# A change to a kernel

A Trainium2 kernel in Tile for eight cores. Each change is traced through the code before it is run; then its result is given, and at the end why.

## The inputs

From the reference program:

~~~python
kernel_name = 'mk_hybrid_d1_jaxref_r8_1b6fe1'
~~~

The reference program's inputs, by name, type and shape, before any split over the cores:

~~~text
L0_attn_a_hidden_states: bfloat16 [8, 256, 256]
L0_attn_a_q_a_w: bfloat16 [192, 256]
L0_attn_a_q_a_ln_w: bfloat16 [192]
L0_attn_a_q_a_ln_b: bfloat16 [192]
L0_attn_a_q_b_w: bfloat16 [2048, 192]
L0_attn_a_q_rope_w: bfloat16 [1024, 192]
L0_attn_a_kv_a_w: bfloat16 [128, 256]
L0_attn_a_kv_a_ln_w: bfloat16 [64]
L0_attn_a_kv_a_ln_b: bfloat16 [64]
L0_attn_a_kv_b_w: bfloat16 [4096, 64]
L0_attn_a_o_w: bfloat16 [256, 2048]
L0_attn_b_W_in: bfloat16 [1024, 256]
L0_attn_b_conv_w: bfloat16 [512, 512]
L0_attn_b_W_x: bfloat16 [160, 512]
L0_attn_b_W_dt: bfloat16 [512, 128]
L0_attn_b_b_dt: bfloat16 [512]
L0_attn_b_D: bfloat16 [512]
L0_attn_b_W_out: bfloat16 [256, 512]
L0_ffn_gate_cp: bfloat16 [2033]
L0_ffn_up_cp: bfloat16 [2033]
L0_ffn_down_cp: bfloat16 [2033]
~~~

## The kernel

This version passes the check below.

~~~python
import math
import ml_dtypes
import numpy as np
import concourse.bass as bass
from concourse import mybir
from concourse.masks import make_identity
F32 = mybir.dt.float32
BF = mybir.dt.bfloat16
AF = mybir.ActivationFunctionType
ALU = mybir.AluOpType
NCORES = 8
NT = 8
NS = 5
N_CP = 2033
N_SAMPLES = 262144
EPS = 1e-5
SCALE = 1.0 / math.sqrt(192.0)
ALLAX = ("core_a", "core_b", "hbm")
def input_shard_spec():
    return {
        "L0_attn_a_hidden_states": (ALLAX, None, None),
        "L0_attn_a_q_b_w": (ALLAX, None),
        "L0_attn_a_q_rope_w": (ALLAX, None),
        "L0_attn_a_kv_b_w": (ALLAX, None),
        "L0_attn_a_o_w": (None, ALLAX),
        "L0_attn_b_W_in": (None, "hbm"),
        "L0_attn_b_conv_w": (("core_a", "core_b"), None),
        "L0_attn_b_D": (("core_a", "core_b"),),
        "L0_attn_b_W_out": (ALLAX, None),
    }
def _spline_table():
    t = np.linspace(0.0, N_CP - 1.0, N_SAMPLES, dtype=np.float64)
    i = np.clip(np.floor(t).astype(np.int64), 0, N_CP - 2)
    f = (t - i).astype(np.float32).astype(np.float64)
    f2, f3 = f * f, f * f * f
    w = [0.5 * (-f + 2 * f2 - f3), 0.5 * (2 - 5 * f2 + 3 * f3), 0.5 * (f + 4 * f2 - 3 * f3), 0.5 * (-f2 + f3)]
    n = np.arange(N_SAMPLES)
    row, col = n // 256, n % 256
    core, p, half, col = row // 128, row % 128, col // 128, col % 128
    taps = np.stack([np.clip(i + k - 1, 0, N_CP - 1) - (254 * core + 2 * p - 3) for k in range(4)])
    low = np.clip(taps.min(0).reshape(NCORES, 128, 2, 128).min(-1), 0, NT - NS)
    beta = np.zeros((NCORES, 128, 2, NS, 128), np.float64)
    for k in range(4):
        tap = taps[k] - low[core, p, half]
        assert tap.min() >= 0 and tap.max() < NS
        np.add.at(beta, (core, p, half, tap, col), w[k])
    mask = (low[..., None] == np.arange(4)).astype(np.float64)
    bf = ml_dtypes.bfloat16
    return beta.reshape(NCORES * 128, 2 * NS * 128).astype(bf), mask.reshape(NCORES * 128, 8).astype(bf)
def _rope_tables():
    inv = 1.0 / 10000.0 ** (np.arange(0, 64, 2, dtype=np.float32) / 64)
    fr = np.outer(np.arange(256, dtype=np.float32), inv)
    emb = np.concatenate([fr, fr], -1)
    cos, sin = np.cos(emb), np.sin(emb)
    sgn = np.concatenate([-np.ones(32), np.ones(32)])
    ssin = sin * sgn
    cq = np.concatenate([cos.T, cos.T], 0)
    sq = np.concatenate([ssin.T, ssin.T], 0)
    ck = np.concatenate([cos[:128], cos[128:]], 1)
    sk = np.concatenate([ssin[:128], ssin[128:]], 1)
    bf = ml_dtypes.bfloat16
    return np.concatenate([cq, sq], 1).astype(bf), np.concatenate([ck, sk], 1).astype(bf)
class _Op:
    def __init__(self, eng, dur, fn, deps, bank, frees, prio):
        self.eng, self.dur, self.fn, self.deps, self.bank, self.frees, self.prio = eng, dur, fn, deps, bank, frees, prio
        self.end = self.val = self.held = None
class _Plan:
    def __init__(self, banks, fill, weight=0.0):
        self.ops, self.free, self.banks, self.fill, self.weight = [], {}, {k: 0.0 for k in banks}, fill, weight
    def op(self, eng, dur, fn, *deps, bank=False, frees=None, prio=0, ahead=0.0):
        one = isinstance(eng, str)
        o = _Op((eng,) if one else eng, (dur,) if one else dur, (fn,) if one else fn, deps, bank, frees, prio)
        o.ahead = ahead
        self.ops.append(o)
        return o
    def start(self, o):
        t = 0.0
        for d in o.deps:
            if isinstance(d, tuple):
                if d[0].end is None:
                    return None
                t = max(t, d[0].end + d[1])
            else:
                t = max(t, d)
        if o.bank:
            if not self.banks:
                return None
            t = max(t, min(self.banks.values()))
        k = min(range(len(o.eng)), key=lambda i: max(t, self.free.get(o.eng[i], 0.0)) + o.dur[i])
        return max(t, self.free.get(o.eng[k], 0.0)), k
    def run(self):
        while self.ops:
            _, _, i, t, k = min((s[0] - o.ahead + self.weight * o.prio, o.prio, i, *s) for i, o in enumerate(self.ops) for s in (self.start(o),) if s)
            o = self.ops.pop(i)
            eng, fn = o.eng[k], o.fn[k]
            gap = t - self.free.get("T", 0.0)
            if eng == "T" and self.fill and gap > 0.3:
                idle = [k for k, f in self.banks.items() if f <= self.free.get("T", 0.0)]
                if len(idle) > 1:
                    self.fill(idle[-1], int(gap * 3.4))
            if o.bank:
                o.held = min(self.banks, key=self.banks.get)
                del self.banks[o.held]
                o.val = fn(o.held)
            else:
                o.val = fn()
            o.end = t + o.dur[k]
            self.free[eng] = o.end
            if o.frees is not None:
                self.banks[o.frees.held] = o.end + 0.15
def kernel(tc, ins, outs):
    nc = tc.nc
    I = {k.replace("L0_", ""): v for k, v in ins.items()}
    out = outs[0]
    V, S, G, T = nc.vector, nc.scalar, nc.gpsimd, nc.tensor
    ENG = mybir.EngineType
    beta_np, shift_np = _spline_table()
    beta_d = nc.inline_tensor(beta_np, name="beta_tab")
    shift_d = nc.inline_tensor(shift_np, name="shift_tab")
    rq_np, rk_np = _rope_tables()
    ropeq_d = nc.inline_tensor(rq_np, name="ropeq_tab")
    ropek_d = nc.inline_tensor(rk_np, name="ropek_tab")
    zero_d = nc.inline_tensor(np.zeros((4, 15), ml_dtypes.bfloat16), name="zero_tab")
    cpd = nc.dram_tensor("cp_pad", [3 * 2048 + 15], BF)
    with tc.sbuf_pool(name="wp", bufs=1) as W, tc.sbuf_pool(name="wk", bufs=2) as K, \
            tc.psum_pool(name="ps", bufs=1) as PS, tc.manual_schedule():
        def st(shape, dt, name):
            return W.tile(shape, dt, name=name)
        def bank(i, dt=F32):
            return PS.tile([128, 512] if dt == F32 else [128, 1024], dt, name="b%d" % i, tag="b%d" % i, bufs=1)
        rs_ = st([96, 2, 256], BF, "rs")
        ra = st([96, 8, 512], BF, "ra")
        qs = st([96, 2, 128], BF, "qs")
        qa = st([96, 8, 256], BF, "qa")
        vs = st([128, 256], BF, "vs")
        va = st([128, 8, 256], BF, "va")
        fs = st([128, 768], BF, "fs")
        fa = st([128, 8, 768], BF, "fa")
        bs = st([128, 384], BF, "bs")
        ba = st([128, 8, 384], BF, "ba")
        os_ = st([128, 2, 256], BF, "os")
        oa = [st([128, 8, 256], BF, "oa%d" % b) for b in range(2)]
        x = st([128, 2, 256], BF, "x")
        qbw = st([128, 2, 192], BF, "qbw")
        kvbw = st([128, 4, 64], BF, "kvbw")
        qrw = st([128, 192], BF, "qrw")
        qaw = st([96, 2, 256], BF, "qaw")
        kvaw = st([128, 256], BF, "kvaw")
        ropek = st([128, 256], BF, "ropek")
        ow = st([128, 2, 256], BF, "ow")
        qlw = st([96, 2], BF, "qlw")
        qlb = st([96, 2], BF, "qlb")
        klw = st([128, 1], BF, "klw")
        klb = st([128, 1], BF, "klb")
        cw = st([128, 3, NT], BF, "cw")
        shift = st([128, 2, 4], BF, "shift")
        beta = st([128, 2, NS, 128], BF, "beta")
        wix = st([128, 4, 128], BF, "wix")
        wiz = st([128, 128], BF, "wiz")
        cvw = st([128, 512], BF, "cvw")
        wo = st([32, 512], BF, "wo")
        dvec = st([128, 1], BF, "dvec")
        ropeq = st([128, 512], BF, "ropeq")
        nc.sync.dma_start(out=x[:], in_=I["attn_a_hidden_states"][0].rearrange("(b p) h -> p b h", p=128))
        nc.sync.dma_start(out=qrw[:], in_=I["attn_a_q_rope_w"][:, :])
        nc.sync.dma_start(out=qbw[:], in_=I["attn_a_q_b_w"].rearrange("(h d) l -> d h l", d=128))
        nc.sync.dma_start(out=kvbw[:], in_=I["attn_a_kv_b_w"].rearrange("(h d) l -> d h l", d=128))
        nc.sync.dma_start(out=qaw[:], in_=I["attn_a_q_a_w"].rearrange("(c p) h -> p c h", p=96))
        nc.sync.dma_start(out=kvaw[:], in_=I["attn_a_kv_a_w"][:, :])
        with nc.allow_non_contiguous_dma(reason="per-partition norm vectors"):
            nc.sync.dma_start(out=qlw[:], in_=I["attn_a_q_a_ln_w"].rearrange("(c p) -> p c", p=96))
            nc.sync.dma_start(out=qlb[:], in_=I["attn_a_q_a_ln_b"].rearrange("(c p) -> p c", p=96))
        pid = nc.sync.partition_id()
        nc.sync.dma_start(out=ropek[:], in_=ropek_d[:, :])
        nc.sync.dma_start(out=ow[:], in_=I["attn_a_o_w"].rearrange("(c p) d -> p c d", p=128))
        ident = st([128, 128], BF, "ident")
        make_identity(nc, ident[:])
        for m, nm in enumerate(("ffn_gate_cp", "ffn_up_cp", "ffn_down_cp")):
            G.dma_start(out=cpd[15 + 2048 * m:15 + 2048 * m + N_CP].rearrange("(o n) -> o n", o=1), in_=I[nm].rearrange("(o n) -> o n", o=1))
        G.dma_start(out=bass.AP(cpd, 0, [[2048, 4], [1, 15]]), in_=zero_d[:, :])
        nc.sync.dma_start(out=shift[:], in_=shift_d[bass.ds(pid * 128, 128), :].rearrange("p (b s) -> p b s", b=2))
        nc.sync.dma_start(out=cw[:], in_=bass.AP(cpd, pid * 254 + 12, [[2, 128], [2048, 3], [1, NT]]))
        nc.sync.dma_start(out=ropeq[:], in_=ropeq_d[:, :])
        nc.sync.dma_start(out=beta[:], in_=beta_d[bass.ds(pid * 128, 128), :].rearrange("p (b j h) -> p b j h", b=2, j=NS))
        nc.sync.dma_start(out=cvw[:], in_=I["attn_b_conv_w"][:, :])
        nc.sync.dma_start(out=wiz[:], in_=I["attn_b_W_in"][bass.ds((pid // 2) * 128 + 512, 128), :])
        nc.sync.dma_start(out=wix[:], in_=I["attn_b_W_in"][0:512, :].rearrange("(c p) h -> p c h", p=128))
        mhalf = st([128, 1], F32, "mhalf")
        V.memset(mhalf[:], -0.5)
        epst = st([128, 1], F32, "epst")
        V.memset(epst[:], EPS)
        ones = st([128, 1], F32, "ones")
        V.memset(ones[:], 1.0)
        kle = st([128, 4], F32, "kle")
        klc = st([128, 2], F32, "klc")
        V.memset(kle[:, 0:1], 1.0)
        V.memset(kle[:, 1:2], 0.0)
        V.memset(kle[:, 2:3], 1.0)
        V.memset(kle[:, 3:4], 0.0)
        qlf = st([96, 4], F32, "qlf")
        warm = st([128, 1], F32, "warm")
        S.activation(warm[:], ones[:], AF.Sqrt, bias=epst[:])
        perm = st([128, 256], BF, "perm")
        for h in range(2):
            V.tensor_copy(perm[:, h * 64:h * 64 + 64], ident[:, (1 - h) * 64:(1 - h) * 64 + 64])
            for u in range(2):
                d0, s0 = 128 + h * 64 + u * 32, (1 - h) * 64 + (1 - u) * 32
                V.tensor_copy(perm[:, d0:d0 + 32], ident[:, s0:s0 + 32])
        def rstd_pow(mv):
            ve = K.tile([128, 1], F32, name="ve")
            V.tensor_scalar(ve[:], mv[:, 1:2], EPS, None, op0=ALU.add)
            rs = K.tile([128, 1], F32, name="rs")
            G.tensor_tensor(rs[:], ve[:], mhalf[:], op=ALU.pow)
            return rs
        def rstd_sqrt(mv, n):
            sd = K.tile([128, n], F32, name="sd%d" % n)
            S.activation(sd[:], mv[:, :, 1], AF.Sqrt, bias=epst[:])
            rs = K.tile([128, n], F32, name="rq%d" % n)
            V.reciprocal(rs[:], sd[:])
            return rs
        def stats(src, dst):
            s6 = K.tile([128, 6], F32, name="s6")
            V.bn_stats(s6[:], src)
            V.bn_aggr(dst, s6[:])
        with tc.collective(replica_groups=[list(range(NCORES))],
                           shared_outs=[qa[:], va[:], fa[:], ba[:], oa[0][:], oa[1][:], ra[:]], sems=7) as cc:
            def bcast(i, dst, src):
                inc = cc.remote_dma_broadcast_einops(dst, src, remote_sem=cc.sems[i], repeat="R p f -> S p R f")
                cc.wait_inc(cc.sems[i], inc, acquire=[dst])
            def busy(n):
                pz = bank(3)
                for _ in range(n):
                    T.matmul(pz[:], lhsT=ident[:], rhs=x[:].rearrange("p b h -> p (b h)"), start=True, stop=True)
            pr = bank(4, BF)
            for c in range(2):
                for k in range(2):
                    T.transpose(pr[0:96, c * 256 + k * 128:c * 256 + k * 128 + 128], qrw[:, c * 96:c * 96 + 96], perm[:, k * 128:k * 128 + 128])
            S.activation(rs_[:].rearrange("p c f -> p (c f)"), pr[0:96, 0:512], AF.Copy)
            bcast(6, ra[:], rs_[:].rearrange("p c f -> p (c f)"))
            mvx = st([128, 2, 2], F32, "mvx")
            rx = st([128, 2], F32, "rx")
            sx = st([128, 2], F32, "sx")
            for b in range(2):
                stats(x[:, b, :], mvx[:, b, :])
                S.activation(sx[:, b:b + 1], mvx[:, b, 1:2], AF.Sqrt, bias=epst[:])
            pa = bank(3)
            for c in range(2):
                for h in range(2):
                    T.matmul(pa[0:96, c * 128 + h * 64:c * 128 + h * 64 + 64], lhsT=qbw[:, h, c * 96:c * 96 + 96],
                             rhs=kvbw[:, 2 * h, :], start=True, stop=True)
            S.activation(qs[:].rearrange("p c f -> p (c f)"), pa[0:96, 0:256], AF.Copy)
            bcast(0, qa[:], qs[:].rearrange("p c f -> p (c f)"))
            G.dma_start(out=klw[0:64, :], in_=I["attn_a_kv_a_ln_w"].rearrange("(p o) -> p o", o=1))
            G.dma_start(out=klb[0:64, :], in_=I["attn_a_kv_a_ln_b"].rearrange("(p o) -> p o", o=1))
            G.dma_start(out=dvec[:], in_=I["attn_b_D"].rearrange("(p o) -> p o", o=1))
            G.dma_start(out=wo[:], in_=I["attn_b_W_out"][:, :])
            xn = st([128, 2, 256], BF, "xn")
            for b in range(2):
                V.reciprocal(rx[:, b:b + 1], sx[:, b:b + 1])
                V.tensor_scalar(xn[:, b, :], x[:, b, :], mvx[:, b, 0:1], rx[:, b:b + 1], op0=ALU.subtract, op1=ALU.mult)
            pw = bank(0, BF)
            wat = st([128, 2, 320], BF, "wat")
            for hb in range(2):
                for c in range(2):
                    T.transpose(pw[:, hb * 320 + c * 96:hb * 320 + c * 96 + 96], qaw[:, c, hb * 128:hb * 128 + 128], ident[0:96, 0:96])
                T.transpose(pw[:, hb * 320 + 192:hb * 320 + 320], kvaw[:, hb * 128:hb * 128 + 128], ident[:])
            S.activation(wat[:].rearrange("p a b -> p (a b)"), pw[:, 0:640], AF.Copy)
            xt = st([128, 2, 256], BF, "xt")
            for b in range(2):
                px = bank(5 + b, BF)
                for hb in range(2):
                    T.transpose(px[:, hb * 128:hb * 128 + 128], xn[:, b, hb * 128:hb * 128 + 128], ident[:])
                V.tensor_copy(xt[:, :, b * 128:b * 128 + 128], px[:, 0:256].rearrange("p (a s) -> p a s", a=2))
            qn = st([128, 2, 192], BF, "qn")
            kc = st([128, 2, 193], BF, "kc")
            V.memset(kc[:, :, 192:193], 1.0)
            V.tensor_copy(qlf[:, 0:2], qlw[:])
            V.tensor_copy(qlf[:, 2:4], qlb[:])
            mvq = st([128, 2, 2], F32, "mvq")
            mvk = st([128, 2, 2], F32, "mvk")
            plk = bank(2)
            plq = bank(1)
            plq1 = bank(4)
            for b in range(2):
                for hb in range(2):
                    T.matmul((plq, plq1)[b][:, 0:192], lhsT=xt[:, hb, b * 128:b * 128 + 128], rhs=wat[:, hb, 0:192], start=(hb == 0), stop=(hb == 1))
            for b in range(2):
                for hb in range(2):
                    T.matmul(plk[:, b * 128:b * 128 + 128], lhsT=xt[:, hb, b * 128:b * 128 + 128], rhs=wat[:, hb, 192:320], start=(hb == 0), stop=(hb == 1))
            busy(4)
            for b in range(2):
                stats((plq, plq1)[b][:, 0:192], mvq[:, b, :])
            sq = K.tile([128, 2], F32, name="sdq")
            S.activation(sq[:], mvq[:, :, 1], AF.Sqrt, bias=epst[:])
            for b in range(2):
                stats(plk[:, b * 128:b * 128 + 64], mvk[:, b, :])
            sk_ = K.tile([128, 2], F32, name="sdk")
            S.activation(sk_[:], mvk[:, :, 1], AF.Sqrt, bias=epst[:])
            rq = K.tile([128, 2], F32, name="rqq")
            V.reciprocal(rq[:], sq[:])
            nmq = K.tile([128, 1], F32, name="nmq")
            V.scalar_tensor_tensor(out=nmq[:], in0=mvq[:, 1, 0:1], scalar=-1.0, in1=rq[:, 1:2], op0=ALU.mult, op1=ALU.mult)
            S.activation(qn[:, 1, :], plq1[:, 0:192], AF.Identity, scale=rq[:, 1:2], bias=nmq[:])
            V.tensor_scalar(qn[:, 0, :], plq[:, 0:192], mvq[:, 0, 0:1], rq[:, 0:1], op0=ALU.subtract, op1=ALU.mult)
            pq = [bank(6, BF), bank(0, BF)]
            for b in (1, 0):
                for c in range(2):
                    T.transpose(pq[c][0:96, b * 128:b * 128 + 128], qn[:, b, c * 96:c * 96 + 96], ident[:])
            rk = K.tile([128, 2], F32, name="rqk")
            V.reciprocal(rk[:], sk_[:])
            nmk = K.tile([128, 2], F32, name="nmk")
            V.scalar_tensor_tensor(out=nmk[:], in0=mvk[:, :, 0], scalar=-1.0, in1=rk[:], op0=ALU.mult, op1=ALU.mult)
            for b in range(2):
                S.activation(kc[:, b, 128:192], plk[:, b * 128:b * 128 + 64], AF.Identity, scale=rk[:, b:b + 1], bias=nmk[:, b:b + 1])
            owt = st([128, 2, 256], BF, "owt")
            qt = st([96, 2, 256], BF, "qt")
            V.tensor_scalar(qt[:, 0, :], pq[0][0:96, 0:256], qlf[:, 0:1], qlf[:, 2:3], op0=ALU.mult, op1=ALU.add)
            S.activation(qt[:, 1, :], pq[1][0:96, 0:256], AF.Identity, scale=qlf[:, 1:2], bias=qlf[:, 3:4])
            S.activation(kc[:, :, 0:64], kc[:, :, 128:192], AF.Copy)
            S.activation(warm[:], ones[:], AF.Exp)
            busy(2)
            ck = ropek[:, 0:128].rearrange("p (b d) -> p b d", b=2)
            sk = ropek[:, 128:256].rearrange("p (b d) -> p b d", b=2)
            pkv = plk[:, 0:256].rearrange("p (b d) -> p b d", b=2)
            k1 = K.tile([128, 2, 64], BF, name="k1")
            k2 = K.tile([128, 2, 64], BF, name="k2")
            V.tensor_tensor(k1[:], pkv[:, :, 64:128], ck, op=ALU.mult)
            V.tensor_tensor(k2[:, :, 0:32], pkv[:, :, 96:128], sk[:, :, 0:32], op=ALU.mult)
            V.tensor_tensor(k2[:, :, 32:64], pkv[:, :, 64:96], sk[:, :, 32:64], op=ALU.mult)
            V.tensor_tensor(kc[:, :, 64:128], k1[:], k2[:], op=ALU.add)
            def key_affine():
                for e in range(2):
                    h = slice(64 * e, 64 * e + 64)
                    for i, v in enumerate((klw, klb)):
                        V.tensor_copy(kle[h, 2 * e + i:2 * e + i + 1], v[0:64, :])
            dg = st([128, 2, NS, 3, 128], BF, "dg")
            cws = st([128, 2, 4, NS * 3], BF, "cws")
            cwh = st([128, 2, 2, NS * 3], BF, "cwh")
            cwb = st([128, 2, NS * 3], BF, "cwb")
            def windows():
                for hb in range(2):
                    for k in range(4):
                        G.tensor_tensor(cws[:, hb, k, :].rearrange("p (j m) -> p j m", m=3), cw[:, :, k:k + NS].rearrange("p m j -> p j m"),
                                        shift[:, hb, k:k + 1].unsqueeze(2).to_broadcast([128, NS, 3]), op=ALU.mult)
                G.tensor_tensor(cwh[:], cws[:, :, 0:2, :], cws[:, :, 2:4, :], op=ALU.add)
                G.tensor_tensor(cwb[:], cwh[:, :, 0, :], cwh[:, :, 1, :], op=ALU.add)
            def diagonals(hb):
                G.affine_select(out=dg[:, hb, :, :, :].rearrange("p j m r -> p (j m) r"),
                                in_=cwb[:, hb, :].unsqueeze(2).to_broadcast([128, NS * 3, 128]),
                                compare_op=ALU.is_equal, fill=0.0, base=0, pattern=[[0, NS * 3], [-1, 128]], channel_multiplier=1)
            windows()
            diagonals(0)
            kt = st([128, 2, 256], BF, "kt")
            def evac(plan, dst, src, n, *deps, **kw):
                return plan.op(("S", "V"), (0.05 + n / 1200, 0.07 + n / 960), (lambda: S.activation(dst, src(), AF.Copy), lambda: V.tensor_copy(dst, src())),
                               *deps, **kw)
            def keys(plan):
                def tr(k):
                    pk = bank(k, BF)
                    for e in range(2):
                        for b in range(2):
                            T.transpose(pk[:, e * 256 + b * 128:e * 256 + b * 128 + 128], kc[:, b, e * 64:e * 64 + 128], ident[:])
                    return pk
                a = plan.op("V", 0.28, key_affine, 0.7, prio=-0.5)
                t = plan.op("T", 0.27, tr, 0.9, bank=True, prio=0)
                e0 = plan.op("V", 0.32, lambda: V.tensor_scalar(kt[:, 0, :], t.val[:, 0:256], kle[:, 0:1], kle[:, 1:2], op0=ALU.mult, op1=ALU.add),
                             (t, 0.2), (a, 0.1), prio=0)
                e1 = plan.op("S", 0.45, lambda: S.activation(kt[:, 1, :], t.val[:, 256:512], AF.Identity, scale=kle[:, 2:3], bias=kle[:, 3:4]),
                             (t, 0.2), (a, 0.1), (e0, -1.0), frees=t, prio=0)
                w = plan.op("V", 0.28, lambda: [V.tensor_copy(klc[h, i:i + 1], v[0:64, :]) for i, v in enumerate((klw, klb)) for h in (slice(0, 64), slice(64, 128))], (a, 2.5), prio=3)
                return e0, e1, w
            def prep_v(plan):
                def tr(k):
                    pr2 = bank(k, BF)
                    for h in range(2):
                        for c in range(2):
                            T.transpose(pr2[:, h * 256 + c * 128:h * 256 + c * 128 + 128], ow[:, c, h * 128:h * 128 + 128], ident[:])
                    return pr2
                def mm(k):
                    pv = bank(k)
                    for h in range(2):
                        T.matmul(pv[h * 64:h * 64 + 64, 0:256], lhsT=kvbw[:, 2 * h + 1, :], rhs=owt[:, h, :], start=True, stop=True)
                    return pv
                t = plan.op("T", 0.27, tr, 1.5, bank=True, prio=3)
                e = evac(plan, owt[:].rearrange("p a b -> p (a b)"), lambda: t.val[:, 0:512], 512, (t, 0.2), frees=t, prio=3)
                m = plan.op("T", 0.27, mm, (e, 0.17), bank=True, prio=3)
                e = evac(plan, vs[:], lambda: m.val[:, 0:256], 256, (m, 0.2), frees=m, prio=3)
                return plan.op("G", 0.4, lambda: bcast(1, va[:], vs[:]), (e, 0.1), prio=3)
            cvd = st([128, 512], BF, "cvd")
            def cvd_mul():
                V.tensor_scalar(cvd[:], cvw[:], dvec[:, 0:1], None, op0=ALU.mult)
            cvt = st([128, 4, 128], BF, "cvt")
            def prep_b(plan):
                def tr(k_):
                    pc = bank(k_, BF)
                    for k in range(4):
                        T.transpose(pc[:, k * 128:k * 128 + 128], cvd[:, k * 128:k * 128 + 128], ident[:])
                    T.transpose(pc[:, 512:640], wiz[:], ident[:])
                    for k in range(4):
                        T.transpose(pc[:, 640 + k * 32:640 + k * 32 + 32], wo[:, k * 128:k * 128 + 128], ident[0:32, 0:32])
                    return pc
                def mm(k_):
                    pm = bank(k_)
                    for k in range(4):
                        T.matmul(pm[:, 0:128], lhsT=wix[:, k, :], rhs=cvt[:, k, :], start=(k == 0), stop=(k == 3))
                    return pm
                v = plan.op("V", 0.27, cvd_mul, 8.0, prio=20)
                t = plan.op("T", 0.67, tr, (v, 0.12), 13.0, bank=True, prio=20)
                c = evac(plan, cvt[:].rearrange("p a b -> p (a b)"), lambda: t.val[:, 0:512], 512, (t, 0.2), prio=20)
                e = evac(plan, bs[:, 128:384], lambda: t.val[:, 512:768], 256, (c, 0.0), frees=t, prio=20)
                m = plan.op("T", 0.27, mm, (c, 0.17), bank=True, prio=20)
                e = evac(plan, bs[:, 0:128], lambda: m.val[:, 0:128], 128, (m, 0.2), (e, 0.0), frees=m, prio=20)
                plan.op("G", 0.4, lambda: bcast(3, ba[:], bs[:]), (e, 0.1), prio=20)
            def prep_f(plan):
                pf = [None, None]
                def mm(hb, js):
                    if js[0] == 0:
                        pf[hb] = bank((7, 1)[hb])
                    for j in js:
                        T.matmul(pf[hb][:, 0:384], lhsT=beta[:, hb, j, :], rhs=dg[:, hb, j, :, :].rearrange("p m r -> p (m r)"),
                                 start=(j == 0), stop=(j == NS - 1))
                g = plan.op("G", 1.85, lambda: diagonals(1), prio=6)
                ends = []
                for hb in range(2):
                    m = plan.op("T", 0.4, lambda hb=hb: mm(hb, (0, 1)), (g, 0.1) if hb else 4.0, prio=10)
                    m = plan.op("T", 0.6, lambda hb=hb: mm(hb, (2, 3, 4)), (m, 0.0), prio=10)
                    e = evac(plan, fs[:, hb * 384:hb * 384 + 256], lambda hb=hb: pf[hb][:, 0:256], 256, (m, 0.2), prio=10)
                    ends += [e, evac(plan, fs[:, hb * 384 + 256:hb * 384 + 384].rearrange("p (q d) -> p q d", q=4),
                                     lambda hb=hb: pf[hb][:, 256:384].rearrange("p (d q) -> p q d", q=4), 128, (e, 0.0), prio=10)]
                plan.op("G", 0.4, lambda: bcast(2, fa[:], fs[:]), *[(e, 0.1) for e in ends], prio=10)
                return ends
            qav = qa[:].rearrange("p r (c f) -> p r c f", c=2)
            rav = ra[:].rearrange("p r (c f) -> p r c f", c=2)
            qe = st([128, 8, 256], BF, "qe")
            qo = st([128, 8, 256], BF, "qo")
            ctxT = st([128, 8, 256], BF, "ctxT")
            rcs = st([128, 32], F32, "rcs")
            cosb = ropeq[:, 0:256].unsqueeze(1).to_broadcast([128, 2, 256])
            sinb = ropeq[:, 256:512].unsqueeze(1).to_broadcast([128, 2, 256])
            v2 = lambda t: t.rearrange("p (u s) -> p u s", u=2)
            def queries(plan, d):
                g2 = slice(2 * d, 2 * d + 2)
                pr = 2 * d - 1.5
                at, first = (0.0, 0.0, 2.0, 3.0)[d], (pr, pr, 0, 0)[d]
                def mm(b, k):
                    p_ = bank(b)
                    for u in range(2):
                        for c in range(2):
                            T.matmul(p_[:, u * 256:u * 256 + 256],
                                     lhsT=(qav[:, 2 * d + u, c, :], rav[:, 2 * d + u, c, 0:128], rav[:, 2 * d + u, c, 128:256])[k], rhs=qt[:, c, :],
                                     start=(c == 0), stop=(c == 1))
                    return p_
                def mult(k, src):
                    t_ = K.tile([128, 2, 256], BF, name="t%d" % k, bufs=4)
                    V.tensor_tensor(t_[:], v2(src[:]), (cosb, sinb)[k - 1], op=ALU.mult)
                    return t_
                def copy():
                    raw = K.tile([128, 512], BF, name="raw")
                    V.tensor_copy(raw[:], m1.val[:])
                    return raw
                def swap():
                    rot = K.tile([128, 512], BF, name="rot")
                    for k in range(4):
                        nc.sync.dma_start(out=rot[k * 32:k * 32 + 32, :], in_=c1.val[(k ^ 1) * 32:(k ^ 1) * 32 + 32, :])
                    return rot
                def add(e, eng):
                    h = slice(64 * e, 64 * e + 64)
                    eng.tensor_tensor((qo, qe)[e][h, g2, :], t1.val[h], t2.val[h], op=ALU.add)
                m1 = plan.op("T", 0.5, lambda b: mm(b, 1), at, bank=True, prio=first)
                if d < 2:
                    t1 = plan.op("V", 0.6, lambda: mult(1, m1.val), (m1, 0.18), frees=m1, prio=pr)
                    m2 = plan.op("T", 0.5, lambda b: mm(b, 2), (m1, 0.0), bank=True, prio=pr)
                    t2 = plan.op("V", 0.6, lambda: mult(2, m2.val), (m2, 0.18), frees=m2, prio=pr)
                else:
                    c1 = plan.op("V", 0.6, copy, (m1, 0.18), frees=m1, prio=first)
                    s1 = plan.op("SP", 2.2, swap, (c1, 0.1), prio=pr)
                    t1 = plan.op("V", 0.34, lambda: mult(1, c1.val), (c1, 0.13), prio=pr)
                    t2 = plan.op("V", 0.34, lambda: mult(2, s1.val), (s1, 2.0), prio=pr)
                m0 = plan.op("T", 0.5, lambda b: mm(b, 0), at, (m1, 0.0), bank=True, prio=pr)
                a0 = evac(plan, qe[0:64, g2, :], lambda: v2(m0.val[0:64, :]), 512, (m0, 0.2), prio=pr)
                a1 = evac(plan, qo[64:128, g2, :], lambda: v2(m0.val[64:128, :]), 512, (a0, 0.0), frees=m0, prio=pr)
                adds = lambda e: (lambda: add(e, V), lambda: add(e, G))
                e1 = plan.op(("V", "G"), (0.34, 1.1), adds(1), (t1, 0.1), (t2, 0.1), prio=pr)
                e0 = plan.op(("V", "G"), (0.34, 1.1), adds(0), (e1, 0.0), prio=pr)
                return [[(a0, 0.17), (e1, 0.15)], [(a1, 0.17), (e0, 0.15)]]
            def pair(plan, p, qs_, ks):
                def scores(b, e):
                    ps_ = bank(b)
                    for kb in range(2):
                        T.matmul(ps_[:, kb * 256:kb * 256 + 256], lhsT=kt[:, e, kb * 128:kb * 128 + 128], rhs=(qe, qo)[e][:, p, :], start=True, stop=True)
                    return ps_
                def exp(s_):
                    pt_ = K.tile([128, 2, 256], BF, name="pt", bufs=16)
                    S.activation(pt_[:].rearrange("p a b -> p (a b)"), s_.val[:], AF.Exp, scale=SCALE)
                    return pt_
                def values(b):
                    pc_ = bank(b)
                    for e in range(2):
                        for qb in range(2):
                            o0 = (qb * 2 + e) * 65
                            for kb in range(2):
                                T.matmul(pc_[:, o0:o0 + 65], lhsT=es[e].val[:, kb, qb * 128:qb * 128 + 128], rhs=kc[:, kb, 128:193], start=(kb == 0), stop=(kb == 1))
                    return pc_[:, 0:260].rearrange("p (g f) -> p g f", f=65)
                rc = rcs[:, 4 * p:4 * p + 4].unsqueeze(2)
                def scale():
                    cx = K.tile([128, 4, 64], BF, name="cx", bufs=8)
                    V.tensor_tensor(cx[:], v.val[:, :, 0:64], rc.to_broadcast([128, 4, 64]), op=ALU.mult)
                    return cx
                def tr(b):
                    px_ = bank(b, BF)
                    cxf = c.val[:].rearrange("p g f -> p (g f)")
                    for qb in range(2):
                        T.transpose(px_[:, qb * 128:qb * 128 + 128], cxf[:, qb * 128:qb * 128 + 128], ident[:])
                    return px_
                es = []
                for e in range(2):
                    s_ = plan.op("T", 0.265, lambda b, e=e: scores(b, e), *qs_[e], (ks[e], 0.17), bank=True, prio=p)
                    es.append(plan.op("S", 0.48, lambda s_=s_: exp(s_), (s_, 0.2), frees=s_, prio=p))
                v = plan.op("T", 0.28, values, (es[0], 0.17), (es[1], 0.17), bank=True, prio=p)
                r = plan.op("V", 0.09, lambda: V.reciprocal(rc, v.val[:, :, 64:65]), (v, 0.2), prio=p, ahead=0.1)
                c = plan.op("V", 0.34, scale, (r, 0.127), frees=v, prio=p, ahead=0.1)
                t = plan.op("T", 0.14, tr, (c, 0.12), bank=True, prio=p)
                x_ = plan.op(("V", "S"), (0.32, 0.46),
                             (lambda: V.tensor_scalar(ctxT[:, p, :], t.val[:, 0:256], klc[:, 0:1], klc[:, 1:2], op0=ALU.mult, op1=ALU.add),
                              lambda: S.activation(ctxT[:, p, :], t.val[:, 0:256], AF.Identity, scale=klc[:, 0:1], bias=klc[:, 1:2])),
                             (t, 0.2), (ks[2], 0.1), frees=t, prio=p)
                return r, es[1], x_
            def ctx_t(p, cx):
                px_ = bank(6, BF)
                cxf = cx[:].rearrange("p g f -> p (g f)")
                for qb in range(2):
                    T.transpose(px_[:, qb * 128:qb * 128 + 128], cxf[:, qb * 128:qb * 128 + 128], ident[:])
                dst = ctxT[:, p, :] if isinstance(p, int) else ctxT[:, p, :].rearrange("p o q -> p (o q)")
                V.tensor_scalar(dst, px_[:, 0:256], klc[:, 0:1], klc[:, 1:2], op0=ALU.mult, op1=ALU.add)
            res = []
            def res_start():
                res[:] = res or [bank(7), bank(1)]
                for b in range(2):
                    T.matmul(res[b][:, 0:256], lhsT=ident[:], rhs=x[:, b, :], start=True, stop=True)
            def o_mm(p):
                for b in range(2):
                    T.matmul(res[b][:, 0:256], lhsT=ctxT[:, p, b * 128:b * 128 + 128], rhs=va[:, p, :], start=False, stop=True, skip_group_check=True)
            def attention():
                plan = _Plan((3, 5, 6, 0, 2, 4), None, 0.0)
                plan.free.update(V=0.7, S=1.8, G=4.0)
                ks = keys(plan)
                qs_ = [queries(plan, d) for d in range(4)]
                pairs = [pair(plan, p, qs_[p // 2], ks) for p in range(8)]
                v = prep_v(plan)
                banks = prep_f(plan)
                prep_b(plan)
                plan.op("S", 1.4, lambda: S.activation(warm[:], ones[:], AF.Silu), *[(pr[1], 0.0) for pr in pairs], prio=9)
                b = plan.op("G", 0.3, bounds, *[(pr[0], 0.13) for pr in pairs], prio=9)
                t = plan.op("T", 0.05, total, (b, 0.12), bank=True, prio=9)
                plan.op("V", 0.1, lambda: flagged(t.val), (t, 0.2), frees=t, prio=9)
                o = plan.op("T", 0.28, res_start, *[(e, 0.17) for e in banks], prio=15)
                for p in range(8):
                    o = plan.op("T", 0.27, lambda p=p: o_mm(p), (o, 0.0), (pairs[p][2], 0.12), (v, 4.5), prio=15)
                plan.run()
            def attention_max():
                res_start()
                with tc.For_i(0, 8) as p:
                    pcx = bank(5)
                    for e in range(2):
                        for qb in range(2):
                            ps_ = bank(3)
                            T.matmul(ps_[:, 0:256], lhsT=(qe, qo)[e][:, bass.ds(p, 1), qb * 128:qb * 128 + 128].rearrange("p o q -> p (o q)"), rhs=kt[:, e, :], start=True, stop=True)
                            mx = K.tile([128, 1], F32, name="mx")
                            V.reduce_max(mx[:], ps_[:, 0:256], axis=mybir.AxisListType.X)
                            nm = K.tile([128, 1], F32, name="nm")
                            V.tensor_scalar(nm[:], mx[:], -SCALE, None, op0=ALU.mult)
                            pe = K.tile([128, 256], BF, name="pe")
                            S.activation(pe[:], ps_[:, 0:256], AF.Exp, scale=SCALE, bias=nm[:])
                            pp = bank(4, BF)
                            for kb in range(2):
                                T.transpose(pp[:, kb * 128:kb * 128 + 128], pe[:, kb * 128:kb * 128 + 128], ident[:])
                            pet = K.tile([128, 256], BF, name="pet")
                            V.tensor_copy(pet[:], pp[:, 0:256])
                            o0 = (qb * 2 + e) * 65
                            for kb in range(2):
                                T.matmul(pcx[:, o0:o0 + 65], lhsT=pet[:, kb * 128:kb * 128 + 128], rhs=kc[:, kb, 128:193], start=(kb == 0), stop=(kb == 1))
                    pcv = pcx[:, 0:260].rearrange("p (g f) -> p g f", f=65)
                    rc = K.tile([128, 4], F32, name="rcm")
                    V.reciprocal(rc[:].unsqueeze(2), pcv[:, :, 64:65])
                    cx = K.tile([128, 4, 64], BF, name="cx", bufs=8)
                    V.tensor_tensor(cx[:], pcv[:, :, 0:64], rc[:].unsqueeze(2).to_broadcast([128, 4, 64]), op=ALU.mult)
                    ctx_t(bass.ds(p, 1), cx)
                    for b in range(2):
                        T.matmul(res[b][:, 0:256], lhsT=ctxT[:, bass.ds(p, 1), b * 128:b * 128 + 128].rearrange("p o q -> p (o q)"),
                                 rhs=va[:, bass.ds(p, 1), :].rearrange("p o q -> p (o q)"), start=False, stop=True, skip_group_check=True)
            fav = fa[:].rearrange("p r (b f) -> p r b f", b=2)
            bav = ba[:].rearrange("p r (k f) -> p r k f", k=3)
            hts = [st([128, 2, 128], BF, "ht%d" % b) for b in range(2)]
            its = [st([128, 8, 128], BF, "it%d" % b) for b in range(2)]
            xns = [st([128, 256], BF, "xns%d" % b) for b in range(2)]
            def fill(k, n):
                pz = bank(k)
                for _ in range(n):
                    T.matmul(pz[:], lhsT=ident[:], rhs=x[:].rearrange("p b h -> p (b h)"), start=True, stop=True)
            def moments(b):
                s6 = K.tile([128, 6], F32, name="s6b", bufs=4)
                mv = K.tile([128, 1, 2], F32, name="mvb", bufs=4)
                ve = K.tile([128, 1], F32, name="veb", bufs=4)
                rs = K.tile([128, 1], F32, name="rsb", bufs=4)
                return mv, rs, (lambda: V.bn_stats(s6[:], res[b][:, 0:256]),
                                lambda: V.bn_aggr(mv[:, 0, :], s6[:]),
                                lambda: V.tensor_scalar(ve[:], mv[:, 0, 1:2], EPS, None, op0=ALU.add),
                                lambda: G.tensor_tensor(rs[:], ve[:], mhalf[:], op=ALU.pow))
            def scaled(plan, b, mv, rs, ready, prio):
                return plan.op("V", 0.46, lambda: V.tensor_scalar(xns[b][:], res[b][:, 0:256], mv[:, 0, 0:1], rs[:, 0:1], op0=ALU.subtract, op1=ALU.mult),
                               ready, prio=prio, ahead=0.25)
            def norm(plan, b, ready, prio, begun=None):
                mv, rs, fs_ = begun or moments(b)
                p = (plan.op("V", 0.33, fs_[0], ready, prio=prio), 0.127) if begun is None else ready
                p = plan.op("V", 0.08, fs_[1], p, prio=prio, ahead=0.25)
                p = plan.op("V", 0.07, fs_[2], (p, 0.127), prio=prio, ahead=0.25)
                p = plan.op("G", 0.51, fs_[3], (p, 0.155), prio=prio, ahead=0.25)
                return scaled(plan, b, mv, rs, (p, 0.07), prio)
            def turn(plan, b, ready, prio):
                def tr(k):
                    pt = bank(k, BF)
                    for hb in range(2):
                        T.transpose(pt[:, hb * 128:hb * 128 + 128], xns[b][:, hb * 128:hb * 128 + 128], ident[:])
                    return pt
                t = plan.op("T", 0.14, tr, ready, bank=True, prio=prio)
                return plan.op("S", 0.27, lambda: S.activation(hts[b][:], t.val[:, 0:256].rearrange("p (a s) -> p a s", a=2), AF.Copy), (t, 0.19),
                               frees=t, prio=prio)
            def gated(plan, b, nblk, gate_l, up_l, down_r, ready, prio):
                ht, it_ = hts[b], its[b]
                def proj(k, wl, j):
                    p_ = bank(k)
                    for u in range(2):
                        for hb in range(2):
                            T.matmul(p_[:, u * 128:u * 128 + 128], lhsT=wl(j + u, hb), rhs=ht[:, hb, :], start=(hb == 0), stop=(hb == 1))
                    return p_
                def silu(g):
                    sg = K.tile([128, 256], BF, name="sg", bufs=8)
                    S.activation(sg[:], g.val[:, 0:256], AF.Silu)
                    return sg
                def mult(j, g, p, u, n):
                    V.tensor_tensor(it_[:, j:j + 2, :].rearrange("p a b -> p (a b)")[:, u:u + n], p.val[:, u:u + n], g.val[:, u:u + n], op=ALU.mult)
                def down(js):
                    for j in js:
                        T.matmul(res[b][:, 0:256], lhsT=it_[:, j, :], rhs=down_r(j), start=False, stop=(j == nblk - 1), skip_group_check=True)
                def gate(j):
                    g = plan.op("T", 0.27, lambda k: proj(k, gate_l, j), (ready, 0.17), bank=True, prio=prio)
                    return plan.op("S", 0.27, lambda: silu(g), (g, 0.2), frees=g, prio=prio)
                gs = {0: gate(0)}
                for j in range(0, nblk, 2):
                    last = j + 2 == nblk
                    if not last:
                        gs[j + 2] = gate(j + 2)
                    p = plan.op("T", 0.27, lambda k, j=j: proj(k, up_l, j), (ready, 0.17), bank=True, prio=prio)
                    n = 128 if last else 256
                    for u in range(0, 256, n):
                        m = plan.op("V", 0.07 + n / 960, lambda j=j, g=gs[j], p=p, u=u, n=n: mult(j, g, p, u, n), (p, 0.17), (gs[j], 0.15),
                                    frees=p if u + n == 256 else None, prio=prio)
                        js = [j + u // 128] if last else [j, j + 1]
                        d = plan.op("T", 0.135 * len(js), lambda js=js: down(js), (m, 0.12), *([(d, 0.0)] if j + u else []), prio=prio - 0.5)
                return d
            def ffn(plan, b, ready, prio):
                return gated(plan, b, 8,
                             lambda j, hb: fav[:, j, hb, 0:128],
                             lambda j, hb: fav[:, j, hb, 128:256],
                             lambda j: fav[:, :, j % 2, 256 + (j // 2) * 32:256 + (j // 2) * 32 + 32], ready, prio)
            def mixer(plan, b, ready, prio):
                return gated(plan, b, 4,
                             lambda j, hb: bav[:, 2 * j + hb, 1, :],
                             lambda j, hb: bav[:, 2 * j + hb, 0, :],
                             lambda j: bav[:, :, 2, j * 32:j * 32 + 32], ready, prio)
            def final(plan, b, ready, prio):
                n = norm(plan, b, ready, prio)
                d = ffn(plan, b, turn(plan, b, (n, 0.12), prio), prio)
                def send():
                    V.tensor_copy(os_[:, b, :], res[b][:, 0:256])
                    bcast(4 + b, oa[b][:], os_[:, b, :])
                    nc.sync.dma_start(out=out[:, b * 128:b * 128 + 128, :].rearrange("r p h -> p r h"), in_=oa[b][:])
                plan.op("V", 0.33, send, (d, 0.17), prio=prio)
            flag = st([1, 1], mybir.dt.int32, "flag")
            outside = st([128, 64], F32, "outside")
            def bounds():
                G.tensor_scalar(outside[:, 0:32], rcs[:], 1e30, None, op0=ALU.is_gt)
                G.tensor_scalar(outside[:, 32:64], rcs[:], 1e-30, None, op0=ALU.is_lt)
            def total(k):
                pb = bank(k)
                T.matmul(pb[0:1, 0:64], lhsT=ones[:], rhs=outside[:], start=True, stop=True)
                return pb
            def flagged(pb):
                V.tensor_reduce(flag[:], pb[0:1, 0:64], axis=mybir.AxisListType.X, op=ALU.max)
            attention()
            first = [moments(b) for b in range(2)]
            steps = [*first[0][2], first[1][2][0]]
            steps[0]()
            redo = nc.values_load(flag[:], min_val=0, max_val=256)
            for f in steps[1:]:
                f()
            with tc.If(redo > 0):
                attention_max()
                for f in steps:
                    f()
                S.activation(warm[:], ones[:], AF.Silu)
            plan = _Plan((0, 3, 5, 6, 4, 2), fill)
            plan.free["T"] = 0.3
            for b in range(2):
                if b == 0:
                    n = scaled(plan, b, *first[b][:2], 1.6, b)
                else:
                    n = norm(plan, b, 1.25, b, first[b])
                f = ffn(plan, b, turn(plan, b, (n, 0.12), b), b)
                n = norm(plan, b, (f, 0.17), 2 + b)
                f = mixer(plan, b, turn(plan, b, (n, 0.12), 2 + b), 2 + b)
                final(plan, b, (f, 0.17), 4 + b)
            plan.run()
~~~

## The check

Each version is built for the chip and then run in the instruction-level simulator with its race detector on. The run must end, and the outputs must be finite and agree with the reference within bounds. A version can fail by a data race, a semaphore race, a deadlock, NaN or inf, wrong values, a read of memory that it has not written, or a refusal by the build. The simulator fills memory that was never written with NaN and refuses most reads of bytes that still belong to an earlier tile. Tile gives a tile its slot at its first write; tiles of one tag take their slots in the order in which the code first writes them, while other ready work may be reordered; a deadlock over slots is found when the kernel is built. The race detector takes semaphore waits and drains, with what follows from them, as order. Queue order serves between TensorE's matmuls and transposes, except in the row-tile case below; on another engine it does not order a compute instruction's write after an earlier compute instruction's read, whatever the distance. It also counts as data races, when nothing orders them, two engines on one PSUM bank and 32-partition quadrant, reads included; two matmuls from different row tiles of one tiling mode into one bank and quadrant; and two Pool instructions in which different Q7 cores both read or both write the same 16 partitions, the cores being counted from each operand's start partition. A wait on an engine's compute instruction covers its earlier compute instructions. Most reads of SBUF or PSUM bytes last written under another tensor's name are refused, padding included.

## Change 1, to the kernel above

~~~diff
--- before.py
+++ after.py
@@ -441,7 +441,7 @@
             def queries(plan, d):
                 g2 = slice(2 * d, 2 * d + 2)
                 pr = 2 * d - 1.5
-                at, first = (0.0, 0.0, 2.0, 3.0)[d], (pr, pr, 0, 0)[d]
+                at, first = (0.0, 0.5, 2.0, 3.0)[d], (pr, 0, 0, 0)[d]
                 def mm(b, k):
                     p_ = bank(b)
                     for u in range(2):
@@ -455,11 +455,11 @@
                     V.tensor_tensor(t_[:], v2(src[:]), (cosb, sinb)[k - 1], op=ALU.mult)
                     return t_
                 def copy():
-                    raw = K.tile([128, 512], BF, name="raw")
+                    raw = K.tile([128, 512], BF, name="raw", bufs=3)
                     V.tensor_copy(raw[:], m1.val[:])
                     return raw
                 def swap():
-                    rot = K.tile([128, 512], BF, name="rot")
+                    rot = K.tile([128, 512], BF, name="rot", bufs=3)
                     for k in range(4):
                         nc.sync.dma_start(out=rot[k * 32:k * 32 + 32, :], in_=c1.val[(k ^ 1) * 32:(k ^ 1) * 32 + 32, :])
                     return rot
@@ -467,7 +467,7 @@
                     h = slice(64 * e, 64 * e + 64)
                     eng.tensor_tensor((qo, qe)[e][h, g2, :], t1.val[h], t2.val[h], op=ALU.add)
                 m1 = plan.op("T", 0.5, lambda b: mm(b, 1), at, bank=True, prio=first)
-                if d < 2:
+                if d < 1:
                     t1 = plan.op("V", 0.6, lambda: mult(1, m1.val), (m1, 0.18), frees=m1, prio=pr)
                     m2 = plan.op("T", 0.5, lambda b: mm(b, 2), (m1, 0.0), bank=True, prio=pr)
                     t2 = plan.op("V", 0.6, lambda: mult(2, m2.val), (m2, 0.18), frees=m2, prio=pr)
@@ -677,13 +677,13 @@
                     nc.sync.dma_start(out=out[:, b * 128:b * 128 + 128, :].rearrange("r p h -> p r h"), in_=oa[b][:])
                 plan.op("V", 0.33, send, (d, 0.17), prio=prio)
             flag = st([1, 1], mybir.dt.int32, "flag")
-            outside = st([128, 64], F32, "outside")
+            outside = st([128, 64], BF, "outside")
             def bounds():
                 G.tensor_scalar(outside[:, 0:32], rcs[:], 1e30, None, op0=ALU.is_gt)
                 G.tensor_scalar(outside[:, 32:64], rcs[:], 1e-30, None, op0=ALU.is_lt)
             def total(k):
                 pb = bank(k)
-                T.matmul(pb[0:1, 0:64], lhsT=ones[:], rhs=outside[:], start=True, stop=True)
+                T.matmul(pb[0:1, 0:64], lhsT=kc[:, 0, 192:193], rhs=outside[:], start=True, stop=True)
                 return pb
             def flagged(pb):
                 V.tensor_reduce(flag[:], pb[0:1, 0:64], axis=mybir.AxisListType.X, op=ALU.max)
~~~

### Trace

1. The hunks in order.
   - `at, first`: d=1 goes from at 0.0 to 0.5 and from prio `pr` to 0. Only plan order changes.
   - `raw` and `rot`: `bufs=3` in place of pool K's 2. Each tile is [128,512] BF, 1024 B per partition.
   - `if d < 1`: d=1 now takes the copy/swap branch, with 3 users of `raw` and `rot`, and 2 users of each of the two `bank` allocations m1 and m0 instead of three banks.
   - `outside`: F32 [128,64] becomes BF.
   - `total`: lhsT `ones[:]` (F32 [128,1]) becomes `kc[:, 0, 192:193]` (BF [128,1]).

2. Space. `raw` and `rot` grow by 1024 B each, and `outside` shrinks by 128 B: net +1920 B per partition. Large tiles for scale: fa 12288, ra 8192, ba 6144, dg 7680, qa/va/oa0/oa1/qe/qo/ctxT 4096 each (28672), pt 16×1024=16384, cx 8×512=4096, t1/t2 4×1024 each=8192, sg 8×512=4096. These sum to 95744. The remaining tiles are a few KiB each at most: x, kt, rope, beta 2560, cvw, wix, cvt, fs and the like, about 35 KiB. The total near 130 KiB is well under about 208 KiB usable, so space is not tight.

3. Slots of `raw`. Does d=1 make a third tile wait on a slot whose release comes later in program order? Writers are c1 for d=1,2,3: three tiles, three slots. No slot is reused, so neither a release wait nor a slot cycle can arise. `rot` likewise: three tiles, three slots. Tags are formed from name, and no other tile is named "raw" or "rot".

4. Slots of t1 and t2, bufs=4: d=0..3 give four tiles each, unchanged, no reuse.

5. Closure variables in `queries(plan, 1)`. `copy` reads m1.val, `swap` reads c1.val, `mult(1, c1.val)` and `mult(2, s1.val)` use c1 and s1, all defined per call. `src[:]` is [128,512] and v2 gives [128,2,256]; cosb is [128,2,256]. Shapes agree. `add` reads t1.val and t2.val, whose ops e1 depends on.

6. Bank freeing. For d=1, c1 has `frees=m1` and is the only reader of m1's bank; m0 is freed by a1. Without m2, nothing is left unfreed. Every bank op in `_Plan` therefore still has a releasing op, and the pool of six returns. Can the planner run out of startable ops? `start` returns None when no bank is free; freeing ops need no bank, and their deps are T ops already run, except for chains such as the `e`-type ones: `v` in pair is freed by c, which needs r; t by x_, which needs ks[2] and that needs only `a`. m0 is freed by a1 after a0. No held bank waits on an op that needs a bank, so the planner cannot stick.

7. Is the swap correct for d=1? The four DMAs write rot partitions k*32 from `(k^1)*32`: exchanges 0↔32 and 64↔96. perm for the second half uses s0=(1-h)*64+(1-u)*32 against first half (1-h)*64: also exchange of 32-blocks. So rot equals the m2 result, up to BF rounding of raw, as for d=2,3. The sine sign sits in ropeq. Values hold.

8. DMA order: rot is written by sync DMAs reading raw; Tile inserts waits from V's copy to the DMA and from the DMA to mult 2. Are SP instructions ahead on that queue dependent on later work? Issued earlier are input loads; the `out` stores come in `send`, later. Three swaps in plan order each wait on their own c1, issued before it in code. No cycle.

9. `bounds` writes BF: G `tensor_scalar` is_gt from F32 rcs gives 0.0 or 1.0, exact in BF. Output dtype conversion on SBUF is ordinary. PSUM is not touched by Pool. Pool's two ops read the same rcs from the same cores and partitions, so different cores never meet.

10. The matmul: both operands now BF, lhsT [128,1], rhs [128,64], output pb[0:1,0:64] fp32. Mixed dtype would be the danger; both changed together. Sums of up to 128 ones accumulate in FP32, exact. The flag conversion to int32 is as before.

11. Who writes `kc[:, 0, 192:193]`? `V.memset(kc[:, :, 192:193], 1.0)`, and the later kc writes cover 128:192, 0:64 and 64:128 only. So the column is 1.0. Element offset 192 is 384 B, 2-byte aligned. `values` already reads 128:193. `ones` stays used by the Sqrt, Exp and Silu warm-ups.

12. Could rcs hold inf or NaN? is_gt on inf gives 1; unchanged by this diff.

13. Weighing: nothing found fails. The riskiest new access is the d=1 `swap` reading raw into `rot`; `bufs=3` matches three users and closes it. The forecast is a pass.

Verdict before the run: it passes the check (chance of passing: 90 in 100).

### Result

The version passed the check.

## Why change 1 passed

A near version deadlocked:

~~~text
concourse.bass_interp.DeadlockException: Deadlock detected!
Tile raw_423 (needed by I-424, InstTensorCopy from kernel.py::459) is waiting for a slot of tag 'raw' (without tag= or offset=, a tile's tag is its name) of pool 'wk' (bufs=2); all of that tag's slots are held by raw_397, raw_408.
Tile b5_448 (needed by I-449, InstMatmult from kernel.py::502) is waiting for a slot of tag 'b5' (without tag= or offset=, a tile's tag is its name) of pool 'ps' (bufs=1); all of that tag's slots are held by b5_399.
If the tiles on a line above must be live at the same time, raise bufs= for their tag or give some of them another tag.
[cut]
~~~

From that version to this one:

~~~diff
--- before.py
+++ after.py
@@ -456,9 +456,9 @@
                     return t_
                 def copy():
-                    raw = K.tile([128, 512], BF, name="raw")
+                    raw = K.tile([128, 512], BF, name="raw", bufs=3)
                     V.tensor_copy(raw[:], m1.val[:])
                     return raw
                 def swap():
-                    rot = K.tile([128, 512], BF, name="rot")
+                    rot = K.tile([128, 512], BF, name="rot", bufs=3)
                     for k in range(4):
                         nc.sync.dma_start(out=rot[k * 32:k * 32 + 32, :], in_=c1.val[(k ^ 1) * 32:(k ^ 1) * 32 + 32, :])
~~~

With `if d < 1`, the copy branch runs for d=1, 2 and 3, so three tiles are named `raw`. Each is released only after its accessors finish: the four swap DMAs and `mult(1, c1.val)`. The copy and that `mult` both run on V, where ready work goes by start time, then prio. The copies carry `first` = 0, while `t1` carries `pr` = 0.5, 2.5 and 4.5, so a third copy can be placed on V ahead of the `mult` that frees an earlier `raw`.

With two slots, that closes a cycle. The near version's message says so: `raw_423`, needed by an InstTensorCopy, waits while "all of that tag's slots are held by raw_397, raw_408". The copy likely sits on V ahead of those tiles' `mult` reads. The `b5_448` line is likely a consequence, its holder `b5_399` being read by the stalled copy itself.

`bufs=3` on `raw` gives three tiles three slots, so no copy waits for a release. `rot` also has three tiles and three slots; the message shown does not name it. The kernel before the change had two users, d=2 and d=3, for two slots.

The rule comes from the message and the stated slot behaviour: a tile takes its slot at its first write, and live tiles beyond `bufs` wait.

On a chip. No chip run of this version is shown, and a pass in the simulator leaves that open.

The trace in hindsight. Step 3 decided it: three `raw` tiles, three slots, no reuse. It gives the right protection, but it never places the copies against the `mult` reads on V, which is what makes two slots fatal.

Step 1 is false in "2 users of each of the two `bank` allocations m1 and m0". For d=1, m1's bank has one reader, `c1`, and m0's has two, `a0` and `a1`; step 6 itself calls c1 "the only reader of m1's bank". The counts in step 2 recompute: 95744 B listed, +1920 B net. Its estimate of the rest is low: the unlisted tiles, `its`, `raw` and `rot` among them, come to about 45 KiB rather than 35, so the total is nearer 139 KiB than 130, still well under 208 KiB.

The result settles the BF flag matmul and the third swap for this check. The `rot` count with two slots is not run alone.

To carry over. When a change sends one more iteration through a branch that allocates tagged tiles, recount the tiles against `bufs`, and see whether a later writer can sit on the same engine ahead of the reader that frees an earlier slot.
